# A change to a kernel

A Trainium2 kernel in raw Bass. Each change is traced through the code before it is run; then its result is given, and at the end why.

## The inputs

The reference program's inputs, by name, type and shape:

~~~text
x: float32 [2, 2048, 512]
itok_B_0_15: int32 [2]
itok_B_0_7: int32 [2]
L0_cond_down_W: float32 [128, 512]
L0_cond_down_b: float32 [128]
L0_cond_up_W: float32 [512, 128]
L0_cond_up_b: float32 [512]
L0_cond_expert_W: float32 [16, 128, 128]
L0_cond_expert_b: float32 [16, 128]
L0_cond_domain_emb: float32 [16, 128]
L0_cond_ln_gamma: float32 [512]
L0_cond_ln_beta: float32 [512]
L1_cond_Wi: float32 [8, 512, 2048]
L1_cond_bi: float32 [8, 2048]
L1_cond_Wo: float32 [8, 2048, 512]
L1_cond_bo: float32 [8, 512]
L1_cond_gamma: float32 [8, 512]
L1_cond_beta: float32 [8, 512]
~~~

## The kernel

This version passes the check below. Parts that the changes do not touch are left out, as marked.

~~~python
from contextlib import ExitStack
import concourse.bass as bass
from concourse import mybir
ALU = mybir.AluOpType
ACT = mybir.ActivationFunctionType
F32 = mybir.dt.float32
F32R = mybir.dt.float32r
I32 = mybir.dt.int32
P = 128
BATCH, SEQ, D = 2, 2048, 512
A = 128
FF = 2048
E0, E1 = 16, 8
EPS0, EPS1 = 1e-5, 1e-12
TOK = 512
SUB = TOK // P
HALF = TOK // 2
KD = D // P
CH = FF // P
BLK = 32
TILES = BATCH * SEQ // TOK
PER_BATCH = SEQ // TOK
WI_AHEAD, WO_AHEAD = 4, 2
WI_RING, WO_RING, H_RING = 4, 4, 4
UP_AT, NORM_AT, TURN_AT, SPLIT_AT = (4, 6, 8, 10), (5, 7, 9, 11), (6, 8, 10, 12), (7, 9, 11, 13)
WARM = (4, 2)
EARLY = 4
LATE = 6
def adapter_ffn(nc, xT_d, x_d, ids_d, down_d, upW_d, exp_d, vec0_d, w_d, bi_d, vec1_d, out_d):
    with ExitStack() as ctx:
        def sb(name, shape, dt=F32):
            return ctx.enter_context(nc.sbuf_tensor(name, shape, dt))
        def sem(name):
            return ctx.enter_context(nc.semaphore(name))
        w_raw = sb("w_raw", [P, CH, 2, D])
        wi = sb("wi", [P, WI_RING, 2, KD, P], F32R)
        wo = sb("wo", [P, WO_RING, 2, D], F32R)
        x1t = [sb(f"x1t{i}", [P, 2, KD, TOK], F32R) for i in range(2)]
        rows = sb("rows", [P, 2, SUB, D])
        h = sb("h", [P, H_RING, 2, TOK], F32R)
        xt_raw = sb("xt_raw", [P, KD, TOK])
        xt = sb("xt", [P, 2, 2, TOK], F32R)
        hid = sb("hid", [P, 2, TOK], F32R)
        down_w = sb("down_w", [P, 2, KD, A], F32R)
        up_w = sb("up_w", [P, 2, D], F32R)
        exp_t = w_raw[:, CH - 1, 0, 0:A]
# ... lines 47 to 49 left out
        bi_now = sb("bi_now", [P, 2, CH])
        down_raw = sb("down_raw", [P, D])
        up_raw = rows[:, 1, 0, :]
        exp_raw = sb("exp_raw", [P, BATCH, 2 * A + 3])
        down_b = exp_raw[:, 0, A:A + 1]
        exp_off = [fold_w[:, b, 1, 0:A] for b in range(BATCH)]
        ident = sb("ident", [P, P])
        up_b = sb("up_b", [P, BATCH, D])
        vec0 = sb("vec0", [P, 2, D])
        g0, be0 = vec0[:, 0, :], vec0[:, 1, :]
        vec1 = sb("vec1", [P, BATCH, 3, D])
        bi = sb("bi", [P, BATCH, CH])
        hid_b = sb("hid_b", [P, BATCH])
        flags = sb("flags", [1, 2 * BATCH])
        ones = rows[:, 1, 1, 0:P]
        up_b_raw = rows[:, 1, 3, :]
        fold_copy = [rows[:, 1, 1 + b, :] for b in range(BATCH)]
        valid = sb("valid", [P, 3, BATCH])
        ids = sb("ids", [1, 4, BATCH], I32)
        idx = sb("idx", [1, 2, BATCH], I32)
        warm = sb("warm", [P, 1])
        neghalf = sb("neghalf", [P, 1])
        stats = [sb(f"stats{i}", [P, SUB, 6]) for i in range(2)]
        mv = [sb(f"mv{i}", [P, SUB, 2]) for i in range(2)]
        var = [sb(f"var{i}", [P, SUB]) for i in range(2)]
        rstd = [sb(f"rstd{i}", [P, SUB]) for i in range(2)]
        ps_h = ctx.enter_context(nc.psum_tensor("ps_h", [P, 2, TOK], F32))
        acc = ctx.enter_context(nc.psum_tensor("acc", [P, SUB, D], F32))
        ps0 = ctx.enter_context(nc.psum_tensor("ps0", [P, 2, TOK], F32))
        def xt_part(u, k):
            return xt[:, k % 2, :, :]
        def fold_bank(b):
            return ps0[:, 0, :] if b else ps_h[:, 1, :]
        def first_gelu(s):
            return w_raw[:, CH - 1, 1, s * P:(s + 1) * P]
        def first_expert(s):
            return w_raw[:, CH - 2, 0, s * P:(s + 1) * P]
        def half(j):
            return slice(j // 2 * HALF, (j // 2 + 1) * HALF)
        def pair(j):
            return slice(j % 2 * 2, j % 2 * 2 + 2)
        def h_slot(t, c):
            return x1t[0][:, :, c - CH + 2, :] if t == TILES - 1 and c >= CH - 2 else h[:, c % H_RING, :, :]
        def wo_slot(t, c):
            return x1t[0][:, :, c - CH + KD, :] if t == TILES - 1 and c >= CH - 2 else wo[:, c % WO_RING, :, :]
        def hidden_bank(t, c):
            return acc[:, c - 2, :] if isinstance(t, int) and t == 0 and c in (2, 3) else ps_h[:, c % 2, :]
        ids_landed = sem("ids_landed")
        exp_hi, exp_off_ready, act_step = sem("exp_hi"), sem("exp_off_ready"), sem("act_step")
        ones_ready, exp_t_ready, hid_b_ready = sem("ones_ready"), sem("exp_t_ready"), sem("hid_b_ready")
        hid_first, mid_done, mid_ready = sem("hid_first"), sem("mid_done"), sem("mid_ready")
        valid_ready = sem("valid_ready")
        flags_ready, flags_spread = sem("flags_ready"), sem("flags_spread")
        down_landed, up_landed, up_b_landed = sem("down_landed"), sem("up_landed"), sem("up_b_landed")
        bias_copied = sem("bias_copied")
        fold_copied = sem("fold_copied")
        exp_landed = [sem(f"exp_landed{b}") for b in range(BATCH)]
        fold_exp_landed = sem("fold_exp_landed")
        gamma_landed, beta_landed = sem("gamma_landed"), sem("beta_landed")
        wi_first = [sem(f"wi_first{c}") for c in range(EARLY)]
        bi_landed = [sem(f"bi_landed{b}") for b in range(BATCH)]
        ffn_landed = [sem(f"ffn_landed{b}") for b in range(BATCH)]
        xt_first = [sem(f"xt_first{k}") for k in range(KD)]
# ... lines 113 to 130 left out
        down_done = sem("down_done")
# ... lines 132 to 144 left out
        res_ready = sem("res_ready")
        def wait(eng, s, value):
            if not isinstance(value, int) or value > 0:
                eng.wait_ge(s, value)
        def ahead(t, bt, bu, c):
            return (t, bt, c) if c < CH else (t + 1, bu, c - CH)
        def for_tiles(tile):
            for t in range(TILES):
                tile(t, t % 2, t // PER_BATCH, (t + 1) // PER_BATCH if t + 1 < TILES else None)
        block = ctx.enter_context(nc.Block())
        @block.sync
        def _(sp):
            sp.dma_start(ids[:, 0:2, :], ids_d.rearrange("p (i b) -> p i b", b=BATCH)).then_inc(ids_landed, 16)
            sp.wait_ge(idx_ready, 1)
            e0 = [sp.value_load(idx[0:1, 0, b:b + 1], min_val=0, max_val=E0 - 1) for b in range(1)]
            sp.dma_start(exp_raw[:, 0, 0:A + 3], exp_d[e0[0], :, 0:A + 3]).then_inc(exp_landed[0], 16)
            sp.dma_start(up_b_raw, vec0_d[:, 0, :]).then_inc(up_b_landed, 16)
            sp.dma_start(up_raw, upW_d).then_inc(up_landed, 16)
            def first_xt(j):
                sp.dma_start(xt_raw[:, pair(j), half(j)], xT_d[0, :, pair(j), half(j)]).then_inc(xt_first[j], 16)
            def first_rows(s):
                sp.dma_start(rows[:, 0, s, :], x_d[0, s, :, :]).then_inc(rows_landed[s], 16)
            first_rows(0)
            first_rows(1)
            sp.dma_start(vec0[:, 0, :], vec0_d[:, 1, :]).then_inc(gamma_landed, 16)
            first_xt(2)
            first_xt(3)
            sp.dma_start(vec0[:, 1, :], vec0_d[:, 2, :]).then_inc(beta_landed, 16)
            sp.dma_start(exp_raw[:, 0, A + 3:], exp_d[e0[0], :, A + 3:]).then_inc(fold_exp_landed, 16)
            first_rows(2)
            first_rows(3)
            sp.wait_ge(idx_ready, 2)
            e1 = [sp.value_load(idx[0:1, 1, b:b + 1], min_val=0, max_val=E1 - 1) for b in range(BATCH)]
            def load_w(b, c):
                sp.dma_start(w_raw[:, c, :, :], w_d[e1[b], c, :, :, :]).then_inc(w_landed[c], 16)
            def load_ffn(b):
                sp.dma_start(vec1[:, b, :, :], vec1_d[e1[b], :, :, :].to_broadcast([P, 3, D])).then_inc(ffn_landed[b], 16)
            for c in range(EARLY):
                sp.dma_start(w_raw[:, c, 0, :], w_d[e1[0], c, :, 0, :]).then_inc(wi_first[c], 16)
            e01 = sp.value_load(idx[0:1, 0, 1:2], min_val=0, max_val=E0 - 1)
            sp.dma_start(exp_raw[:, 1, A + 1:], exp_d[e01, :, A + 1:]).then_inc(exp_landed[1], 16)
            for b in range(BATCH):
                sp.dma_start(bi[:, b, :], bi_d[e1[b], :, :]).then_inc(bi_landed[b], 16)
            for c in (0, 1):
                sp.dma_start(w_raw[:, c, 1, :], w_d[e1[0], c, :, 1, :]).then_inc(w_landed[c], 16)
            sp.wait_ge(down_done, KD)
            sp.dma_start(xt_raw[:, :, :], xT_d[1, :, :, :]).then_inc(xt_landed, 16)
            for c in range(2, EARLY):
                sp.dma_start(w_raw[:, c, 1, :], w_d[e1[0], c, :, 1, :]).then_inc(w_landed[c], 16)
            for c in range(EARLY, 8):
                load_w(0, c)
# ... lines 196 to 202 left out
            sp.wait_ge(up_w_ready, 1)
            sp.wait_ge(valid_ready, 1)
            sp.wait_ge(fold_done, 2)
            sp.wait_ge(up_b_ready, 2)
            sp.wait_ge(fold_split, 2)
            for s in range(SUB):
                sp.wait_ge(xb_ready, s + 1)
                sp.dma_start(rows[:, 1, s, :], x_d[1, s, :, :]).then_inc(rows_landed[s], 16)
            load_ffn(1)
            def load_xt(u):
                sp.wait_ge(xt_split, KD * (u - 1))
                sp.dma_start(xt_raw[:, :, :], xT_d[u, :, :, :]).then_inc(xt_landed, 16)
            def store_y(t, s, parity):
                sp.wait_ge(y_ready, SUB * t + s + 1)
                sp.dma_start(out_d[t, s, :, :], rows[:, parity, s, :]).then_inc(y_stored[s], 16)
            def load_rows(u, s, parity):
                sp.wait_ge(y_stored[s], 16 * (u - 1))
                sp.dma_start(rows[:, parity, s, :], x_d[u, s, :, :]).then_inc(rows_landed[s], 16)
            def turn(t, parity, xt_too):
                if xt_too:
                    load_xt(t + 2)
                store_y(t - 1, 0, 1 - parity)
                for s in range(1, SUB):
                    store_y(t - 1, s, 1 - parity)
                    load_rows(t + 1, s - 1, 1 - parity)
                load_rows(t + 1, SUB - 1, 1 - parity)
# ... lines 229 to 240 left out
            for s in range(SUB):
                sp.wait_ge(y_stored[s], 16 * TILES)
        @block.gpsimd
        def _(pool):
# ... lines 245 to 249 left out
            def wi_rest(t, c):
                pool.wait_ge(wi_hi, CH * t + c + 1)
                slot = wi[:, c % WI_RING, :, :, :]
                pool.tensor_tensor(slot[:, 1], w_raw[:, c, 0, :].rearrange("p (k i) -> p k i", k=KD),
                                   slot[:, 0].bitcast(F32), ALU.subtract).then_inc(wi_lo, 1)
            def wo_rest(t, c):
                pool.wait_ge(wo_hi, CH * t + c + 1)
                slot = wo_slot(t, c)
                pool.tensor_tensor(slot[:, 1], w_raw[:, c, 1, :], slot[:, 0].bitcast(F32),
                                   ALU.subtract).then_inc(wo_lo, 1)
            def inverse_root(blk, t, s):
                pool.wait_ge(var_ready[blk], SUB * t + s + 1)
                pool.tensor_tensor(rstd[blk][:, s:s + 1], var[blk][:, s:s + 1], neghalf[:, :],
                                   ALU.pow).then_inc(rstd_ready[blk], 1)
            def add_up_bias(u, bu, s, parity):
                pool.wait_ge(rows_landed[s], 16 * (u + 1))
                pool.sem_inc(rows_seen, 1)
                r = rows[:, parity, s, :]
                pool.tensor_tensor(r, r, up_b[:, bu, :], ALU.add).then_inc(xb_ready, 1)
            def add_out_bias(u, bu, s, parity):
                pool.wait_ge(turned, SUB * u + s + 1)
                pool.sem_inc(turned_seen, 1)
                r = rows[:, parity, s, :]
                pool.tensor_tensor(r, r, vec1[:, bu, 0, :], ALU.add).then_inc(res_ready, 1)
            pool.wait_ge(valid_ready, 1)
            pool.wait_ge(const_ready, 3)
            for b in range(BATCH):
                pool.tensor_scalar(exp_off[b], ident[:, :], valid[:, 1, b:b + 1], None, ALU.mult).then_inc(exp_off_ready, 1)
            def add_raw_bias(s):
                pool.wait_ge(rows_landed[s], 16)
                pool.sem_inc(rows_seen, 1)
                pool.wait_ge(xb_ready, s)
                r = rows[:, 0, s, :]
                pool.tensor_tensor(r, r, up_b_raw, ALU.add).then_inc(xb_ready, 1)
            def up_bias(b):
                pool.wait_ge(bias_copied, b + 1)
                pool.tensor_tensor(up_b[:, b, :], up_b[:, b, :], up_b_raw, ALU.add).then_inc(up_b_ready, 1)
            def expert_weights(b):
                pool.wait_ge(exp_hi, b + 1)
                pool.wait_ge(exp_off_ready, b + 1)
                pool.tensor_tensor(exp_w[b], exp_w[b], exp_off[b].bitcast(F32),
                                   ALU.add).then_inc(exp_w_ready, 1)
            def fold_rest(b):
                pool.wait_ge(fold_copied, b + 1)
                pool.tensor_tensor(fold_w[:, b, 1, :], fold_copy[b], fold_w[:, b, 0, :].bitcast(F32),
                                   ALU.subtract).then_inc(fold_split, 1)
            pool.wait_ge(up_b_landed, 16)
            add_raw_bias(1)
            inverse_root(0, 0, 0)
            add_raw_bias(2)
            expert_weights(0)
            inverse_root(0, 0, 1)
            wi_rest(0, 0)
            wi_rest(0, 1)
            add_raw_bias(3)
            expert_weights(1)
            wi_rest(0, 2)
            inverse_root(0, 0, 2)
            wi_rest(0, 3)
            inverse_root(0, 0, 3)
            wo_rest(0, 0)
            wo_rest(0, 1)
            up_bias(0)
            fold_rest(0)
            fold_rest(1)
            pool.wait_ge(ffn_landed[0], 16)
            def tile(t, parity, bt, bu):
                more = bu is not None
                for c in range(CH):
# ... lines 319 to 327 left out
                    if more and c in NORM_AT:
                        inverse_root(0, t + 1, NORM_AT.index(c))
                    if more or c + WO_AHEAD < CH:
                        wo_rest(*ahead(t, bt, bu, c + WO_AHEAD)[::2])
# ... lines 332 to 337 left out
                        pool.wait_ge(ffn_landed[1], 16)
            for_tiles(tile)
            t = TILES - 1
            for s in range(SUB):
                inverse_root(1, t, s)
        @block.scalar
        def _(act):
            act.dma_start(down_raw[:, :], down_d).then_inc(down_landed, 16)
            for j in (0, 1):
                act.dma_start(xt_raw[:, pair(j), half(j)], xT_d[0, :, pair(j), half(j)]).then_inc(xt_first[j], 16)
            act.wait_ge(const_ready, 2)
            act.activation(warm[:, :], neghalf[:, :], ACT.Gelu)
            def xt_round(u, k):
                act.wait_ge(xt_landed, 16 * u)
                act.wait_ge(down_done, KD * u + k - 1)
                act.activation(xt_part(u, k)[:, 0], xt_raw[:, k, :], ACT.Copy).then_inc(xt_hi, 1)
            def hidden_bias(b):
                act.wait_ge(valid_ready, 1)
                act.wait_ge(exp_landed[b], 16)
                act.activation(hid_b[:, b:b + 1], exp_raw[:, b, A + 1:A + 2], ACT.Identity, scale=valid[:, 0, b:b + 1],
                               bias=exp_raw[:, b, A + 2:A + 3]).then_inc(hid_b_ready, 1)
            def first_hidden(s):
                act.wait_ge(down_done, s // 2 * 2 + 2)
                act.activation(first_gelu(s), ps0[:, s // 2, s * P:(s + 1) * P], ACT.Gelu,
                               bias=down_b).then_inc(hid_first, 1)
            def first_mid(s):
                act.wait_ge(hid_b_ready, 1)
                act.wait_ge(mid_done, s + 1)
                act.activation(first_expert(s), ps_h[:, s % 2, 0:P], ACT.Identity,
                               bias=hid_b[:, 0:1]).then_inc(mid_ready, 1)
            def hidden(u):
                act.wait_ge(down_done, KD * (u + 1))
                act.activation(hid[:, 0, :], ps0[:, 0, :], ACT.Gelu, bias=down_b)
                act.activation(ps0[:, 0, :], ps0[:, 0, :], ACT.Gelu, bias=down_b).then_inc(hid_hi, 1)
            def fold_round(b):
                act.wait_ge(fold_done, b + 1)
                act.activation(fold_w[:, b, 0, :], fold_bank(b), ACT.Copy).then_inc(fold_hi, 1)
                act.activation(fold_copy[b], fold_bank(b), ACT.Copy).then_inc(fold_copied, 1)
            def x1t_round(u, s, parity):
                act.wait_ge(turned, SUB * u + s + 1)
                act.activation(x1t[parity][:, 0, :, s * P:(s + 1) * P],
                               ps0[:, s % 2, :].rearrange("p (k i) -> p k i", k=KD), ACT.Copy).then_inc(x1t_hi, 1)
            def wi_round(t, bt, c):
                if isinstance(t, int) and t == 0 and c < EARLY:
                    act.wait_ge(wi_first[c], 16)
                else:
                    act.wait_ge(w_landed[c], 16 * (bt + 1))
                wait(act, mm1_done, CH * t + c - WI_RING + 1)
                act.activation(wi[:, c % WI_RING, 0, :, :],
                               w_raw[:, c, 0, :].rearrange("p (k i) -> p k i", k=KD), ACT.Copy).then_inc(wi_hi, 1)
            def wo_round(t, bt, c):
                act.wait_ge(w_landed[c], 16 * (bt + 1))
                if t == TILES - 1 and c >= CH - 2:
                    act.wait_ge(mm1_done, CH * t)
                else:
                    wait(act, mm2_done, SUB * (CH * t + c - WO_RING + 1))
                act.activation(wo_slot(t, c)[:, 0, :], w_raw[:, c, 1, :], ACT.Copy).then_inc(wo_hi, 1)
            def gelu(t, c, parity):
                first = isinstance(t, int) and t == 0
                if c == 0 and first:
                    act.wait_ge(bi_landed[0], 16)
                elif c == 0:
                    act.wait_ge(bi_now_ready, t)
                act.wait_ge(mm1_done, CH * t + c + 1)
                bias = bi[:, 0, c:c + 1] if first else bi_now[:, parity, c:c + 1]
                bank = hidden_bank(t, c)
                act.activation(h_slot(t, c)[:, 0, :], bank, ACT.Gelu, bias=bias)
                act.activation(bank, bank, ACT.Gelu, bias=bias).then_inc(gelu_done, 1)
            def expert_scale(b, landed):
                act.wait_ge(valid_ready, 1)
                act.wait_ge(landed, 16)
                act.activation(exp_w[b], exp_raw[:, b, A + 3:], ACT.Identity,
                               scale=valid[:, 0, b:b + 1]).then_inc(exp_hi, 1)
            def expert_bias(b):
                wait(act, bias_done, b)
                act.wait_ge(hid_b_ready, b + 1)
                act.activation(exp_b[:, 0, :], hid_b[:, b:b + 1].to_broadcast([P, P]), ACT.Copy).then_inc(act_step, 1)
                act.wait_ge(act_step, b + 1)
                act.activation(exp_b[:, 1, :], exp_b[:, 0, :].bitcast(F32), ACT.Identity, scale=-1.0,
                               bias=hid_b[:, b:b + 1]).then_inc(exp_b_ready, 1)
            def copy_bias(b, bank):
                act.wait_ge(bias_done, b + 1)
                act.activation(up_b[:, b, :], bank, ACT.Copy).then_inc(bias_copied, 1)
            hidden_bias(0)
            first_hidden(0)
            first_hidden(1)
            first_mid(0)
            first_mid(1)
            expert_bias(0)
            first_hidden(2)
            first_hidden(3)
            first_mid(2)
            first_mid(3)
            expert_scale(0, fold_exp_landed)
            x1t_round(0, 0, 0)
            wi_round(0, 0, 0)
            wi_round(0, 0, 1)
            wi_round(0, 0, 2)
            x1t_round(0, 1, 0)
            fold_round(0)
            wi_round(0, 0, 3)
            hidden_bias(1)
            expert_scale(1, exp_landed[1])
            fold_round(1)
            copy_bias(0, ps0[:, 1, :])
            expert_bias(1)
            for c in range(WO_AHEAD):
                wo_round(0, 0, c)
            x1t_round(0, 2, 0)
            x1t_round(0, 3, 0)
            xt_round(1, 0)
            xt_round(1, 1)
            for c in range(EARLY):
                gelu(0, c, 0)
            copy_bias(1, ps0[:, 1, :])
            def tile(t, parity, bt, bu):
                more = bu is not None
                for c in range(CH):
                    if more and c in SPLIT_AT:
                        x1t_round(t + 1, SPLIT_AT.index(c), 1 - parity)
                    if more and c in (0, 1) and not (isinstance(t, int) and t == 0 and c == 0):
                        xt_round(t + 1, 2 * c)
# ... lines 460 to 472 left out
            for_tiles(tile)
        @block.vector
        def _(dve):
            steps = [0]
            def step(ins):
                steps[0] += 1
                ins.then_inc(setup_step, 1)
                dve.wait_ge(setup_step, steps[0])
            dve.memset(ones, 1.0).then_inc(ones_ready, 1)
            dve.wait_ge(ids_landed, 16)
            dve.tensor_scalar(idx[:, 0, :], ids[:, 0, :], 0.0, float(E0 - 1), ALU.max, ALU.min).then_inc(idx_ready, 1)
            step(dve.tensor_scalar(ids[:, 2, :], ids[:, 1, :], 0.0, float(E1), ALU.is_lt, ALU.mult))
            step(dve.tensor_tensor(ids[:, 3, :], ids[:, 1, :], ids[:, 2, :], ALU.add))
            dve.tensor_scalar(idx[:, 1, :], ids[:, 3, :], 0.0, float(E1 - 1), ALU.max, ALU.min).then_inc(idx_ready, 1)
            is_valid, is_not = flags[:, 0:BATCH], flags[:, BATCH:2 * BATCH]
            step(dve.tensor_scalar(is_valid, ids[:, 0, :], 0.0, None, ALU.is_ge))
            step(dve.tensor_scalar(is_not, ids[:, 0, :], float(E0), None, ALU.is_lt))
            step(dve.tensor_tensor(is_valid, is_valid, is_not, ALU.mult))
            dve.tensor_scalar(is_not, is_valid, -1.0, 1.0, ALU.mult, ALU.add).then_inc(flags_ready, 1)
            def split(dst_hi, dst_lo, src):
                step(dve.tensor_copy(dst_hi, src))
                step(dve.tensor_tensor(dst_lo, src, dst_hi.bitcast(F32), ALU.subtract))
            def chunks(a, n=KD):
                return a.rearrange("p (k i) -> p k i", k=n)
            def xt_rest(u, k):
                dve.wait_ge(xt_hi, KD * (u - 1) + k + 1)
                part = xt_part(u, k)
                dve.tensor_tensor(part[:, 1], xt_raw[:, k, :], part[:, 0].bitcast(F32),
                                  ALU.subtract).then_inc(xt_split, 1)
            def hid_rest(u):
                dve.wait_ge(hid_hi, u)
                dve.tensor_tensor(hid[:, 1, :], ps0[:, 0, :], hid[:, 0, :].bitcast(F32),
                                  ALU.subtract).then_inc(hid_split, 1)
            def normalize(blk, t, subs, part, row, gamma, beta, eps, done):
# ... lines 507 to 525 left out
            def adapter_sum(u, s, parity, bank):
                r = rows[:, parity, s, :]
                dve.wait_ge(up_done, SUB * u + s + 1)
                dve.wait_ge(xb_ready, SUB * u + s + 1)
                dve.tensor_tensor(bank, bank, r, ALU.add).then_inc(sum_ready[0], 1)
            def adapter_rows(u, subs, parity, bank):
                normalize(0, u, subs, bank, lambda s: rows[:, parity, s, :], g0, be0, EPS0, x1_ready)
            def turn_blocks(u, s, parity):
                dve.wait_ge(x1_ready, SUB * u + s + 1)
                for q in range(P // BLK):
                    for g in range(P // BLK):
                        src = chunks(rows[q * BLK:(q + 1) * BLK, parity, s, :])[:, :, g * BLK:(g + 1) * BLK]
                        dst = chunks(ps0[g * BLK:(g + 1) * BLK, s % 2, :])[:, :, q * BLK:(q + 1) * BLK]
                        last = dve.transpose(dst, src)
                last.then_inc(turned, 1)
            def x1t_rest(u, s, parity):
                dve.wait_ge(x1t_hi, SUB * u + s + 1)
                part = x1t[parity][:, :, :, s * P:(s + 1) * P]
                dve.tensor_tensor(part[:, 1], chunks(ps0[:, s % 2, :]), part[:, 0].bitcast(F32),
                                  ALU.subtract).then_inc(x1t_split, 1)
            def h_rest(t, c):
                dve.wait_ge(gelu_done, CH * t + c + 1)
                dve.tensor_tensor(h_slot(t, c)[:, 1, :], hidden_bank(t, c), h_slot(t, c)[:, 0, :].bitcast(F32),
                                  ALU.subtract).then_inc(h_split, 1)
            def take_acc(t, s, parity):
                if isinstance(t, int) and t == TILES - 1:
                    dve.wait_ge(mm2_done, SUB * (CH * t + CH - LATE) + (s + 1) * LATE + (s == 0))
                else:
                    dve.wait_ge(mm2_done, SUB * (CH * t + CH - 1) + s + 1)
                dve.wait_ge(res_ready, SUB * t + s + 1)
                r = rows[:, parity, s, :]
                to = acc[:, s, :] if isinstance(t, int) and t == TILES - 1 else r
                dve.tensor_tensor(to, acc[:, s, :], r, ALU.add).then_inc(sum_ready[1], 1)
            def out_rows(t, bt, subs, parity):
                row = lambda s: rows[:, parity, s, :]
                normalize(1, t, subs, row, row, vec1[:, bt, 1, :], vec1[:, bt, 2, :],
                          EPS1, y_ready)
            def last_stats(s):
                t = TILES - 1
                dve.wait_ge(sum_ready[1], SUB * t + s + 1)
                dve.bn_stats(stats[1][:, s, :], acc[:, s, :]).then_inc(stats_ready[1], 1)
                dve.wait_ge(stats_ready[1], SUB * t + s + 1)
                dve.bn_aggr(mv[1][:, s, :], stats[1][:, s, :]).then_inc(mv_ready[1], 1)
                dve.wait_ge(mv_ready[1], SUB * t + s + 1)
                dve.tensor_scalar(var[1][:, s:s + 1], mv[1][:, s, 1:2], EPS1, None, ALU.add).then_inc(var_ready[1], 1)
            def last_center(s):
                dve.scalar_tensor_tensor(out=acc[:, s, :], in0=acc[:, s, :], scalar=mv[1][:, s, 0:1],
                                         in1=vec1[:, BATCH - 1, 1, :], op0=ALU.subtract,
                                         op1=ALU.mult).then_inc(centered[1], 1)
            def last_scale(s):
                t = TILES - 1
                dve.wait_ge(centered[1], SUB * t + s + 1)
                dve.wait_ge(rstd_ready[1], SUB * t + s + 1)
                dve.scalar_tensor_tensor(out=rows[:, 1, s, :], in0=acc[:, s, :], scalar=rstd[1][:, s:s + 1],
                                         in1=vec1[:, BATCH - 1, 2, :], op0=ALU.mult, op1=ALU.add).then_inc(y_ready, 1)
            dve.wait_ge(down_landed, 16)
            step(dve.tensor_copy(down_w[:, 0, :, :], chunks(down_raw[:, :])))
            dve.tensor_tensor(down_w[:, 1, :, :], chunks(down_raw[:, :]), down_w[:, 0, :, :].bitcast(F32),
                              ALU.subtract).then_inc(down_w_ready, 1)
            dve.wait_ge(flags_spread, 1)
            dve.tensor_copy(valid[:, 0:2, :], ps0[:, 1, 0:2 * BATCH].rearrange("p (i b) -> p i b", b=BATCH)).then_inc(valid_ready, 1)
            dve.wait_ge(exp_landed[0], 16)
            dve.wait_ge(exp_off_ready, 1)
            dve.wait_ge(valid_ready, 1)
            dve.scalar_tensor_tensor(out=exp_t, in0=exp_raw[:, 0, 0:A], scalar=valid[:, 0, 0:1],
                                     in1=exp_off[0].bitcast(F32), op0=ALU.mult, op1=ALU.add).then_inc(exp_t_ready, 1)
            dve.wait_ge(up_landed, 16)
            step(dve.tensor_copy(up_w[:, 0, :], up_raw))
            dve.tensor_tensor(up_w[:, 1, :], up_raw, up_w[:, 0, :].bitcast(F32), ALU.subtract).then_inc(up_w_ready, 1)
            dve.wait_ge(up_b_landed, 16)
            dve.wait_ge(rows_landed[0], 16)
            dve.sem_inc(rows_seen, 1)
            dve.tensor_tensor(rows[:, 0, 0, :], rows[:, 0, 0, :], up_b_raw, ALU.add).then_inc(xb_ready, 1)
            def acc_part(s):
                return acc[:, s, :]
            def first_stats(s):
                dve.wait_ge(sum_ready[0], s + 1)
                dve.bn_stats(stats[0][:, s, :], acc[:, s, :]).then_inc(stats_ready[0], 1)
            def first_var(s):
                dve.wait_ge(stats_ready[0], s + 1)
                dve.bn_aggr(mv[0][:, s, :], stats[0][:, s, :]).then_inc(mv_ready[0], 1)
                dve.wait_ge(mv_ready[0], s + 1)
                dve.tensor_scalar(var[0][:, s:s + 1], mv[0][:, s, 1:2], EPS0, None, ALU.add).then_inc(var_ready[0], 1)
            def first_center(s):
                dve.scalar_tensor_tensor(out=acc[:, s, :], in0=acc[:, s, :], scalar=mv[0][:, s, 0:1], in1=g0,
                                         op0=ALU.subtract, op1=ALU.mult).then_inc(centered[0], 1)
            def first_scale(s):
                dve.wait_ge(centered[0], s + 1)
                dve.wait_ge(rstd_ready[0], s + 1)
                dve.scalar_tensor_tensor(out=rows[:, 0, s, :], in0=acc[:, s, :], scalar=rstd[0][:, s:s + 1], in1=be0,
                                         op0=ALU.mult, op1=ALU.add).then_inc(x1_ready, 1)
# ... lines 617 to 621 left out
            adapter_sum(0, 1, 0, acc_part(1))
            dve.wait_ge(beta_landed, 16)
            first_scale(0)
            first_stats(1)
# ... lines 626 to 683 left out
        def _(pe):
            def three(out, left, right, start, stop):
                pe.matmul(out, left[0], right[0], start=start, stop=False)
                pe.matmul(out, left[0], right[1], start=False, stop=False)
                return pe.matmul(out, left[1], right[0], start=False, stop=stop)
            def up_products(bank, c, parity, a, b):
                for k in range(KD):
                    last = three(bank[:, a:b], [wi[:, c % WI_RING, i, k, :] for i in (0, 1)],
                                 [x1t[parity][:, i, k, a:b] for i in (0, 1)], k == 0, k == KD - 1)
                return last
            def up_layer(t, c, parity):
                n = CH * t + c
                pe.wait_ge(wi_lo, n + 1)
                if c == 0:
                    pe.wait_ge(x1t_split, SUB * (t + 1))
                wait(pe, h_split, n - 1)
                up_products(ps_h[:, c % 2, :], c, parity, 0, TOK).then_inc(mm1_done, 1)
            def down_product(t, c, s):
                three(acc[:, s, :], [h_slot(t, c)[:, i, s * P:(s + 1) * P] for i in (0, 1)],
                      [wo_slot(t, c)[:, i, :] for i in (0, 1)], c == 0, c == CH - 1).then_inc(mm2_done, 1)
            def down_layer(t, c):
                n = CH * t + c
                pe.wait_ge(wo_lo, n + 1)
                pe.wait_ge(h_split, n + 1)
                first = isinstance(t, int) and t == 0 and c == 0
                for s in (2, 3, 0, 1) if first else range(SUB):
                    if first and s < 2:
                        pe.wait_ge(h_split, s + 3)
                    elif c == 0:
                        wait(pe, sum_ready[1], SUB * (t - 1) + s + 1)
                    down_product(t, c, s)
            def adapter_down(u, k):
                pe.wait_ge(xt_split, KD * (u - 1) + k + 1)
                if k == 0:
                    pe.wait_ge(x1t_split, SUB * u - 1)
                three(ps0[:, 0, :], [down_w[:, i, k, :] for i in (0, 1)], [xt_part(u, k)[:, i] for i in (0, 1)],
                      k == 0, k == KD - 1).then_inc(down_done, 1)
            def first_down(j):
                if j == 0:
                    pe.wait_ge(down_landed, 16)
                pe.wait_ge(xt_first[j], 16)
                for k in (j % 2 * 2, j % 2 * 2 + 1):
                    last = pe.matmul(ps0[:, j // 2, half(j)], down_raw[:, k * A:(k + 1) * A], xt_raw[:, k, half(j)],
                                     start=k == 0, stop=k == KD - 1)
                last.then_inc(down_done, 1)
            def first_mid(s):
                pe.wait_ge(exp_t_ready, 1)
                pe.wait_ge(hid_first, s + 1)
                wait(pe, mid_ready, s - 1)
                pe.matmul(ps_h[:, s % 2, 0:P], exp_t, first_gelu(s), start=True, stop=True).then_inc(mid_done, 1)
            def first_up(s):
                pe.wait_ge(up_landed, 16)
                pe.wait_ge(mid_ready, s + 1)
                pe.matmul(acc[:, s, :], first_expert(s), up_raw, start=True, stop=True).then_inc(up_done, 1)
            def fold_product(b):
                pe.wait_ge(exp_w_ready, b + 1)
                pe.wait_ge(up_landed, 16)
                pe.matmul(fold_bank(b), exp_w[b], up_raw, start=True, stop=True).then_inc(fold_done, 1)
            def bias_product(b, bank):
                pe.wait_ge(exp_b_ready, b + 1)
                pe.wait_ge(up_w_ready, 1)
                three(bank, [exp_b[:, i, :] for i in (0, 1)], [up_w[:, i, :] for i in (0, 1)],
                      True, True).then_inc(bias_done, 1)
            def first_early(s):
                bank, at = ps_h[:, 0, :], slice((s - 1) * P, (s + 1) * P)
                pe.wait_ge(wi_lo, 1)
                pe.wait_ge(x1t_hi, s + 1)
                for k in range(KD):
                    for i in (0, 1):
                        pe.matmul(bank[:, at], wi[:, 0, i, k, :], x1t[0][:, 0, k, at], start=k + i == 0, stop=False)
                pe.wait_ge(x1t_split, s + 1)
                for k in range(KD):
                    last = pe.matmul(bank[:, at], wi[:, 0, 0, k, :], x1t[0][:, 1, k, at], start=False, stop=k == KD - 1)
                return last
            def adapter_up(u, bu, s, bank):
                pe.wait_ge(hid_split, u)
                three(bank, [hid[:, i, s * P:(s + 1) * P] for i in (0, 1)],
                      [fold_w[:, bu, i, :] for i in (0, 1)], True, True).then_inc(up_done, 1)
            def turn(s):
                pe.wait_ge(x1_ready, s + 1)
                for k in range(KD):
                    last = pe.transpose(ps0[:, s % 2, k * P:(k + 1) * P], rows[:, 0, s, k * P:(k + 1) * P], ident[:, :])
                last.then_inc(turned, 1)
            def keep_warm(n, bank):
                for _ in range(n):
                    pe.matmul(bank[:, 0:P], ones, ones, start=True, stop=True)
            def early_products(c, s):
                pe.wait_ge(wi_lo, c + 1)
                return up_products(hidden_bank(0, c), c, 0, (s - 1) * P, (s + 1) * P)
            pe.wait_ge(ones_ready, 1)
            keep_warm(WARM[0], ps_h[:, 1, :])
            pe.wait_ge(flags_ready, 1)
            pe.matmul(ps0[:, 1, 0:2 * BATCH], ones[0:1, :], flags[:, :], start=True, stop=True).then_inc(flags_spread, 1)
            keep_warm(WARM[1], ps_h[:, 1, :])
            pe.wait_ge(const_ready, 3)
            first_down(0)
            first_down(1)
            first_mid(0)
            first_mid(1)
            first_up(0)
            first_up(1)
            pe.wait_ge(valid_ready, 1)
            first_down(2)
            first_down(3)
            first_mid(2)
            first_mid(3)
            turn(0)
            first_up(2)
            pe.wait_ge(mid_ready, SUB)
            fold_product(0)
            turn(1)
            first_up(3)
            first_early(1)
            pe.wait_ge(fold_copied, 1)
            early_products(1, 1)
            fold_product(1)
            bias_product(0, ps0[:, 1, :])
            early_products(2, 1)
            pe.wait_ge(fold_copied, 2)
# ... lines 803 to 847 left out
def kernel(x, itok_B_0_15, itok_B_0_7, L0_cond_down_W, L0_cond_down_b, L0_cond_up_W, L0_cond_up_b,
           L0_cond_expert_W, L0_cond_expert_b, L0_cond_domain_emb, L0_cond_ln_gamma, L0_cond_ln_beta,
           L1_cond_Wi, L1_cond_bi, L1_cond_Wo, L1_cond_bo, L1_cond_gamma, L1_cond_beta):
    import numpy as np
    import concourse.bacc as bacc
    from concourse.bass_utils import run_bass_kernel_spmd
    x = np.asarray(x)
    wi = np.asarray(L1_cond_Wi).reshape(E1, KD, P, CH, P).transpose(0, 3, 2, 1, 4).reshape(E1, CH, P, 1, D)
    wo = np.asarray(L1_cond_Wo).reshape(E1, CH, P, 1, D)
    arrays = {
        "xT": x.reshape(TILES, TOK, KD, P).transpose(0, 3, 2, 1),
        "x": x.reshape(TILES, SUB, P, D),
        "ids": np.concatenate([np.asarray(itok_B_0_15), np.asarray(itok_B_0_7)]).reshape(1, 2 * BATCH),
        "down": np.asarray(L0_cond_down_W).reshape(A, KD, P).transpose(2, 1, 0).reshape(P, KD * A),
        "up_w": np.asarray(L0_cond_up_W).T,
        "exp": np.concatenate([np.asarray(L0_cond_expert_W).transpose(0, 2, 1),
                               np.broadcast_to(np.asarray(L0_cond_down_b).reshape(1, A, 1), (E0, A, 1)),
                               np.asarray(L0_cond_expert_b).reshape(E0, A, 1),
                               np.asarray(L0_cond_domain_emb).reshape(E0, A, 1),
                               np.asarray(L0_cond_expert_W)], axis=2),
        "vec0": np.broadcast_to(np.stack([np.asarray(L0_cond_up_b), np.asarray(L0_cond_ln_gamma),
                                          np.asarray(L0_cond_ln_beta)]).reshape(1, 3, D), (P, 3, D)),
        "w": np.concatenate([wi, wo], axis=3),
        "bi": np.asarray(L1_cond_bi).reshape(E1, CH, P).transpose(0, 2, 1),
        "vec1": np.stack([np.asarray(L1_cond_bo), np.asarray(L1_cond_gamma),
                          np.asarray(L1_cond_beta)], axis=1).reshape(E1, 1, 3, D),
    }
    nc = bacc.Bacc("TRN2", target_bir_lowering=False, num_devices=1, dynamic_dma_scratch_size=1024)
    ins, args = {}, []
    for name, a in arrays.items():
        a = np.ascontiguousarray(a)
        ins[f"in_{name}"] = a
        args.append(nc.dram_tensor(f"in_{name}", a.shape, mybir.dt.from_np(a.dtype), kind="ExternalInput").ap())
    args.append(nc.dram_tensor("out", (TILES, SUB, P, D), F32, kind="ExternalOutput").ap())
# ... lines 882 to 885 left out
~~~

## The check

Each version is built for the chip and then run in the instruction-level simulator with its race detector on. The run must end, and the outputs must be finite and agree with the reference within bounds. A version can fail by a data race, a semaphore race, a deadlock, NaN or inf, wrong values, a read of memory that it has not written, or a refusal by the build. The simulator fills memory that was never written with NaN and refuses most reads of bytes that still belong to an earlier tile.

## Change 1, to the kernel above

~~~diff
--- before.py
+++ after.py
@@ -23,10 +23,10 @@
 WI_AHEAD, WO_AHEAD = 4, 2
 WI_RING, WO_RING, H_RING = 4, 4, 4
 UP_AT, NORM_AT, TURN_AT, SPLIT_AT = (4, 6, 8, 10), (5, 7, 9, 11), (6, 8, 10, 12), (7, 9, 11, 13)
-WARM = (4, 2)
+WARM = (5, 2)
 EARLY = 4
 LATE = 6
-def adapter_ffn(nc, xT_d, x_d, ids_d, down_d, upW_d, exp_d, vec0_d, w_d, bi_d, vec1_d, out_d):
+def adapter_ffn(nc, xT0_d, xT_d, x_d, ids_d, down_d, upW_d, exp_d, vec0_d, w_d, bi_d, vec1_d, out_d):
     with ExitStack() as ctx:
         def sb(name, shape, dt=F32):
             return ctx.enter_context(nc.sbuf_tensor(name, shape, dt))
@@ -60,11 +60,11 @@
         vec1 = sb("vec1", [P, BATCH, 3, D])
         bi = sb("bi", [P, BATCH, CH])
         hid_b = sb("hid_b", [P, BATCH])
-        flags = sb("flags", [1, 2 * BATCH])
         ones = rows[:, 1, 1, 0:P]
         up_b_raw = rows[:, 1, 3, :]
         fold_copy = [rows[:, 1, 1 + b, :] for b in range(BATCH)]
-        valid = sb("valid", [P, 3, BATCH])
+        flags = sb("flags", [P, 2 * BATCH])
+        valid = sb("valid", [P, 2, BATCH])
         ids = sb("ids", [1, 4, BATCH], I32)
         idx = sb("idx", [1, 2, BATCH], I32)
         warm = sb("warm", [P, 1])
@@ -84,10 +84,10 @@
             return w_raw[:, CH - 1, 1, s * P:(s + 1) * P]
         def first_expert(s):
             return w_raw[:, CH - 2, 0, s * P:(s + 1) * P]
-        def half(j):
-            return slice(j // 2 * HALF, (j // 2 + 1) * HALF)
-        def pair(j):
-            return slice(j % 2 * 2, j % 2 * 2 + 2)
+        def first_part(s):
+            return xt_raw.rearrange("p k t -> p (k t)")[:, s * D:(s + 1) * D]
+        def first_bank(s):
+            return ps0[:, s % 2, s * P:(s + 1) * P]
         def h_slot(t, c):
             return x1t[0][:, :, c - CH + 2, :] if t == TILES - 1 and c >= CH - 2 else h[:, c % H_RING, :, :]
         def wo_slot(t, c):
@@ -158,18 +158,16 @@
             sp.wait_ge(idx_ready, 1)
             e0 = [sp.value_load(idx[0:1, 0, b:b + 1], min_val=0, max_val=E0 - 1) for b in range(1)]
             sp.dma_start(exp_raw[:, 0, 0:A + 3], exp_d[e0[0], :, 0:A + 3]).then_inc(exp_landed[0], 16)
-            sp.dma_start(up_b_raw, vec0_d[:, 0, :]).then_inc(up_b_landed, 16)
-            sp.dma_start(up_raw, upW_d).then_inc(up_landed, 16)
-            def first_xt(j):
-                sp.dma_start(xt_raw[:, pair(j), half(j)], xT_d[0, :, pair(j), half(j)]).then_inc(xt_first[j], 16)
+            def first_xt(s):
+                sp.dma_start(first_part(s), xT0_d[s, :, :]).then_inc(xt_first[s], 16)
             def first_rows(s):
                 sp.dma_start(rows[:, 0, s, :], x_d[0, s, :, :]).then_inc(rows_landed[s], 16)
             first_rows(0)
             first_rows(1)
             sp.dma_start(vec0[:, 0, :], vec0_d[:, 1, :]).then_inc(gamma_landed, 16)
             first_xt(2)
+            sp.dma_start(vec0[:, 1, :], vec0_d[:, 2, :]).then_inc(beta_landed, 16)
             first_xt(3)
-            sp.dma_start(vec0[:, 1, :], vec0_d[:, 2, :]).then_inc(beta_landed, 16)
             sp.dma_start(exp_raw[:, 0, A + 3:], exp_d[e0[0], :, A + 3:]).then_inc(fold_exp_landed, 16)
             first_rows(2)
             first_rows(3)
@@ -179,10 +177,10 @@
                 sp.dma_start(w_raw[:, c, :, :], w_d[e1[b], c, :, :, :]).then_inc(w_landed[c], 16)
             def load_ffn(b):
                 sp.dma_start(vec1[:, b, :, :], vec1_d[e1[b], :, :, :].to_broadcast([P, 3, D])).then_inc(ffn_landed[b], 16)
+            e01 = sp.value_load(idx[0:1, 0, 1:2], min_val=0, max_val=E0 - 1)
+            sp.dma_start(exp_raw[:, 1, A + 1:], exp_d[e01, :, A + 1:]).then_inc(exp_landed[1], 16)
             for c in range(EARLY):
                 sp.dma_start(w_raw[:, c, 0, :], w_d[e1[0], c, :, 0, :]).then_inc(wi_first[c], 16)
-            e01 = sp.value_load(idx[0:1, 0, 1:2], min_val=0, max_val=E0 - 1)
-            sp.dma_start(exp_raw[:, 1, A + 1:], exp_d[e01, :, A + 1:]).then_inc(exp_landed[1], 16)
             for b in range(BATCH):
                 sp.dma_start(bi[:, b, :], bi_d[e1[b], :, :]).then_inc(bi_landed[b], 16)
             for c in (0, 1):
@@ -297,14 +295,14 @@
             add_raw_bias(1)
             inverse_root(0, 0, 0)
             add_raw_bias(2)
+            inverse_root(0, 0, 1)
             expert_weights(0)
-            inverse_root(0, 0, 1)
             wi_rest(0, 0)
+            expert_weights(1)
             wi_rest(0, 1)
             add_raw_bias(3)
-            expert_weights(1)
+            inverse_root(0, 0, 2)
             wi_rest(0, 2)
-            inverse_root(0, 0, 2)
             wi_rest(0, 3)
             inverse_root(0, 0, 3)
             wo_rest(0, 0)
@@ -344,7 +342,9 @@
         def _(act):
             act.dma_start(down_raw[:, :], down_d).then_inc(down_landed, 16)
             for j in (0, 1):
-                act.dma_start(xt_raw[:, pair(j), half(j)], xT_d[0, :, pair(j), half(j)]).then_inc(xt_first[j], 16)
+                act.dma_start(first_part(j), xT0_d[j, :, :]).then_inc(xt_first[j], 16)
+            act.dma_start(up_raw, upW_d).then_inc(up_landed, 16)
+            act.dma_start(up_b_raw, vec0_d[:, 0, :]).then_inc(up_b_landed, 16)
             act.wait_ge(const_ready, 2)
             act.activation(warm[:, :], neghalf[:, :], ACT.Gelu)
             def xt_round(u, k):
@@ -357,8 +357,8 @@
                 act.activation(hid_b[:, b:b + 1], exp_raw[:, b, A + 1:A + 2], ACT.Identity, scale=valid[:, 0, b:b + 1],
                                bias=exp_raw[:, b, A + 2:A + 3]).then_inc(hid_b_ready, 1)
             def first_hidden(s):
-                act.wait_ge(down_done, s // 2 * 2 + 2)
-                act.activation(first_gelu(s), ps0[:, s // 2, s * P:(s + 1) * P], ACT.Gelu,
+                act.wait_ge(down_done, s + 1)
+                act.activation(first_gelu(s), first_bank(s), ACT.Gelu,
                                bias=down_b).then_inc(hid_first, 1)
             def first_mid(s):
                 act.wait_ge(hid_b_ready, 1)
@@ -420,8 +420,8 @@
                 act.activation(up_b[:, b, :], bank, ACT.Copy).then_inc(bias_copied, 1)
             hidden_bias(0)
             first_hidden(0)
+            first_mid(0)
             first_hidden(1)
-            first_mid(0)
             first_mid(1)
             expert_bias(0)
             first_hidden(2)
@@ -431,13 +431,13 @@
             expert_scale(0, fold_exp_landed)
             x1t_round(0, 0, 0)
             wi_round(0, 0, 0)
+            hidden_bias(1)
+            expert_scale(1, exp_landed[1])
             wi_round(0, 0, 1)
+            x1t_round(0, 1, 0)
             wi_round(0, 0, 2)
-            x1t_round(0, 1, 0)
             fold_round(0)
             wi_round(0, 0, 3)
-            hidden_bias(1)
-            expert_scale(1, exp_landed[1])
             fold_round(1)
             copy_bias(0, ps0[:, 1, :])
             expert_bias(1)
@@ -479,12 +479,13 @@
                 ins.then_inc(setup_step, 1)
                 dve.wait_ge(setup_step, steps[0])
             dve.memset(ones, 1.0).then_inc(ones_ready, 1)
+            step(dve.memset(flags[:, :], 0.0))
             dve.wait_ge(ids_landed, 16)
             dve.tensor_scalar(idx[:, 0, :], ids[:, 0, :], 0.0, float(E0 - 1), ALU.max, ALU.min).then_inc(idx_ready, 1)
             step(dve.tensor_scalar(ids[:, 2, :], ids[:, 1, :], 0.0, float(E1), ALU.is_lt, ALU.mult))
             step(dve.tensor_tensor(ids[:, 3, :], ids[:, 1, :], ids[:, 2, :], ALU.add))
             dve.tensor_scalar(idx[:, 1, :], ids[:, 3, :], 0.0, float(E1 - 1), ALU.max, ALU.min).then_inc(idx_ready, 1)
-            is_valid, is_not = flags[:, 0:BATCH], flags[:, BATCH:2 * BATCH]
+            is_valid, is_not = flags[0:1, 0:BATCH], flags[0:1, BATCH:2 * BATCH]
             step(dve.tensor_scalar(is_valid, ids[:, 0, :], 0.0, None, ALU.is_ge))
             step(dve.tensor_scalar(is_not, ids[:, 0, :], float(E0), None, ALU.is_lt))
             step(dve.tensor_tensor(is_valid, is_valid, is_not, ALU.mult))
@@ -583,7 +584,7 @@
             dve.tensor_tensor(down_w[:, 1, :, :], chunks(down_raw[:, :]), down_w[:, 0, :, :].bitcast(F32),
                               ALU.subtract).then_inc(down_w_ready, 1)
             dve.wait_ge(flags_spread, 1)
-            dve.tensor_copy(valid[:, 0:2, :], ps0[:, 1, 0:2 * BATCH].rearrange("p (i b) -> p i b", b=BATCH)).then_inc(valid_ready, 1)
+            dve.tensor_copy(valid[:, :, :], ps0[:, 1, 0:2 * BATCH].rearrange("p (i b) -> p i b", b=BATCH)).then_inc(valid_ready, 1)
             dve.wait_ge(exp_landed[0], 16)
             dve.wait_ge(exp_off_ready, 1)
             dve.wait_ge(valid_ready, 1)
@@ -718,14 +719,16 @@
                     pe.wait_ge(x1t_split, SUB * u - 1)
                 three(ps0[:, 0, :], [down_w[:, i, k, :] for i in (0, 1)], [xt_part(u, k)[:, i] for i in (0, 1)],
                       k == 0, k == KD - 1).then_inc(down_done, 1)
-            def first_down(j):
-                if j == 0:
+            def first_down(s, ks=range(KD)):
+                if s == 0:
                     pe.wait_ge(down_landed, 16)
-                pe.wait_ge(xt_first[j], 16)
-                for k in (j % 2 * 2, j % 2 * 2 + 1):
-                    last = pe.matmul(ps0[:, j // 2, half(j)], down_raw[:, k * A:(k + 1) * A], xt_raw[:, k, half(j)],
+                pe.wait_ge(xt_first[s], 16)
+                wait(pe, hid_first, s - 1)
+                for k in ks:
+                    down = pe.matmul(first_bank(s), down_raw[:, k * A:(k + 1) * A], first_part(s)[:, k * P:(k + 1) * P],
                                      start=k == 0, stop=k == KD - 1)
-                last.then_inc(down_done, 1)
+                if k == KD - 1:
+                    down.then_inc(down_done, 1)
             def first_mid(s):
                 pe.wait_ge(exp_t_ready, 1)
                 pe.wait_ge(hid_first, s + 1)
@@ -773,16 +776,16 @@
             pe.wait_ge(ones_ready, 1)
             keep_warm(WARM[0], ps_h[:, 1, :])
             pe.wait_ge(flags_ready, 1)
-            pe.matmul(ps0[:, 1, 0:2 * BATCH], ones[0:1, :], flags[:, :], start=True, stop=True).then_inc(flags_spread, 1)
+            pe.matmul(ps0[:, 1, 0:2 * BATCH], ones, flags[:, :], start=True, stop=True).then_inc(flags_spread, 1)
             keep_warm(WARM[1], ps_h[:, 1, :])
             pe.wait_ge(const_ready, 3)
             first_down(0)
-            first_down(1)
+            first_down(1, (0, 1))
             first_mid(0)
+            first_down(1, (2, 3))
+            first_up(0)
             first_mid(1)
-            first_up(0)
             first_up(1)
-            pe.wait_ge(valid_ready, 1)
             first_down(2)
             first_down(3)
             first_mid(2)
@@ -855,6 +858,7 @@
     wi = np.asarray(L1_cond_Wi).reshape(E1, KD, P, CH, P).transpose(0, 3, 2, 1, 4).reshape(E1, CH, P, 1, D)
     wo = np.asarray(L1_cond_Wo).reshape(E1, CH, P, 1, D)
     arrays = {
+        "xT0": x.reshape(TILES, SUB, P, KD, P)[0].transpose(0, 3, 2, 1).reshape(SUB, P, D),
         "xT": x.reshape(TILES, TOK, KD, P).transpose(0, 3, 2, 1),
         "x": x.reshape(TILES, SUB, P, D),
         "ids": np.concatenate([np.asarray(itok_B_0_15), np.asarray(itok_B_0_7)]).reshape(1, 2 * BATCH),
~~~

### Trace

1. Hunks in order.
- `WARM` 4→5; new argument `xT0_d`.
- `flags` becomes [P,4]; `valid` becomes [P,2,2].
- `half`/`pair` give way to `first_part(s)` (`xt_raw` flat columns s·512..) and `first_bank(s)` (`ps0` bank s%2, columns s·128..).
- SP: the `up_b_raw` and `up_raw` loads leave; `first_xt` rewritten; the beta and `exp_raw[:,1]` loads move earlier.
- Pool: `inverse_root`, `expert_weights`, `wi_rest` reordered.
- ACT: loads of `first_part(0..1)`, `up_raw`, `up_b_raw`; `first_hidden` waits `down_done ≥ s+1`; `first_mid(0)` precedes `first_hidden(1)`; `hidden_bias(1)` and `expert_scale(1)` move earlier.
- DVE: memset of `flags`; row-0 views; copy into the whole of `valid`.
- PE: new `first_down(s, ks)`; flags matmul with full `ones`; new order; `pe.wait_ge(valid_ready, 1)` removed.
- Host: `xT0`.

2. Layout. `xT0[s, p, k·128+i] = x[token s·128+i, feature k·128+p]`, so `first_part(s)[:, k*P:(k+1)*P]` is [feature, token], and the output is [A, 128 tokens] of sub-tile s. The four parts cover flat columns 0..2047 once each. `xT0` comes first in `arrays`, matching the signature. The layout is right.

3. Flags matmul. `ones` is [128,128] and `flags` is [128,4]. Rows 1..127 are zeroed by `step(dve.memset(...))`, whose wait precedes the row-0 writes, and `flags_ready` follows them. The sum over partitions equals row 0. The printed code uses only `valid[:, 0]` and `valid[:, 1]`, which fit the smaller shape.

4. `down_done` counts. One increment per s, at k=3: 1, 2, 3, 4. The call `first_down(1, (0, 1))` ends at k=1 and adds nothing. The total of 4 = `KD` still releases SP's `sp.wait_ge(down_done, KD)`. The split group in `ps0` bank 1 has only `first_mid(0)` between its halves, and that writes `ps_h[:, 0]`, so its written-bits survive.

5. Bank reuse among the firsts. The banks are:
- s=0: bank 0, columns 0..127
- s=1: bank 1, columns 128..255
- s=2: bank 0, columns 256..383
- s=3: bank 1, columns 384..511

`wait(pe, hid_first, s - 1)` gives nothing for s=0 and s=1, 1 for s=2 and 2 for s=3. So s=2 follows ACT's read of bank 0 and s=3 follows ACT's read of s=1 in bank 1. `turn(0)` comes after `first_mid(3)`, which waits `hid_first ≥ 4`. These are ordered.

6. The removed wait. The flags matmul writes `ps0[:, 1, 0:4]`, and DVE reads it with `dve.tensor_copy(valid[:, :, :], ps0[:, 1, 0:2 * BATCH]...)`, raising `valid_ready`. Before the change, j=0,1 wrote bank 0, and `pe.wait_ge(valid_ready, 1)` stood before j=2, the first write into bank 1. Now s=1 is the first write into bank 1. Is it ordered after the DVE read?

PE waits between the flags matmul and `first_down(1, (0, 1))`:
- `const_ready ≥ 3`. Its increments are left out. Pool's first printed line after the gap is `pool.wait_ge(valid_ready, 1)`, and no printed line ties `const_ready` to the copy.
- `down_landed ≥ 16` and `xt_first[0] ≥ 16`, `xt_first[1] ≥ 16`. All three DMAs are issued at the head of ACT's stream, before any ACT wait.
- `wait(pe, hid_first, 0)` emits nothing, since the value is not above 0.

None of these follows `valid_ready`. The first PE wait that does is `exp_t_ready` in `first_mid(0)`, which comes after the k=0 and k=1 matmuls of s=1.

7. Can the two overlap in time? The DVE copy sits behind `dve.wait_ge(down_landed, 16)` and two operations on `down_raw` of 512 columns each. PE is released by the same `down_landed`, runs four matmuls for s=0, and starts on bank 1 once `xt_first[1]` has landed, the third DMA on ACT's queue. Both reach bank 1 shortly after the same events. The bytes are disjoint: columns 0..3 against 128..255, on all 128 partitions, so every quadrant is shared. The Trainium skill, "PSUM — Partial Sum Buffer", states that a TensorE write and a VectorE read in one bank × quadrant collide even at disjoint columns, and that guarding must go by bank, not by address. `start=True` clears bits and not data, so the flag values themselves stay. Finding: an unordered PE write and DVE read in `ps0` bank 1.

8. Deadlock in the opening PE/ACT order? PE `first_down(0)` → ACT `first_hidden(0)` (needs 1) → PE `first_mid(0)` → ACT `first_mid(0)` (`mid_done ≥ 1`) → PE finishes s=1 (`down_done` 2) → ACT `first_hidden(1)` → PE `first_mid(1)`. `first_up(0)` needs `mid_ready ≥ 1`, given earlier. s=2 and s=3 need `hid_first` 1 and 2, both raised already. `exp_t_ready` needs `exp_off_ready`, which Pool raises after `valid_ready`. No cycle forms.

9. Moved ACT and Pool work. `hidden_bias(1)` and `expert_scale(1)` wait `exp_landed[1] ≥ 16`, whose DMA SP issues after `idx_ready ≥ 2`, with no compute wait. `hid_b_ready` counts 1 then 2; `first_mid` waits for 1 after `hidden_bias(0)` on the same engine. Pool `expert_weights(1)` needs `exp_hi ≥ 2`; ACT reaches `expert_scale(1)` after `x1t_round(0,0,0)` and `wi_round(0,0,0)`, which need `turned ≥ 1` and `wi_first[0]`. `turned ≥ 1` rests on `inverse_root(0,0,0)`, earlier in Pool's order. `x1t_round(0,1,0)` needs `turn(1)`, behind `fold_product(0)` (`exp_w_ready ≥ 1`) and `x1_ready ≥ 2` (`inverse_root(0,0,1)`), both ahead of `wi_rest(0,2)` on Pool. The DVE order for these sub-tiles is left out (lines 617–621, 626–683), as are the definitions of `exp_w`, `fold_w` and `exp_b`.

10. Does `inverse_root(0,0,2)` before `wi_rest(0,2)` block? It needs `var_ready[0] ≥ 3`, from `first_up(2)` and `xb_ready ≥ 3`. `first_up(2)` needs `turn(0)` and `mid_ready ≥ 3`, and neither needs `wi_lo`. The printed lines show no cycle.

11. Moved DMAs. `up_raw` and `up_b_raw` keep their own semaphores, and every printed reader waits for 16. `up_raw` is `rows[:,1,0]`, `up_b_raw` is `rows[:,1,3]` and `ones` is `rows[:,1,1,0:128]`, all disjoint. These are plain fp32 copies, legal from ACT. SBUF barely changes in size.

12. Weighing. Layout, counts and ordering close everywhere except step 6–7. The missing order between `first_down(1, (0, 1))` and the copy into `valid` exists on every schedule, lies at the very start of the kernel, and is met before any reordering in steps 9–10 could stall. What is uncertain is whether the detector judges disjoint columns of one bank as a conflict; the check names bank conflicts among data races. The forecast is a data race on `ps0` bank 1.

Verdict before the run: it fails with a data race (chance of passing: 17 in 100).

### Result

The version failed with a data race.

~~~text
PsumBankConflict: PSUM bank conflict (core 0): PE WRITE(ps0) and the earlier DVE READ(ps0) both use PSUM bank 7, partitions 0-31, and nothing orders them: the earlier instruction is DVE instruction #13 and engine PE is only synchronized with DVE instructions through #10.
Prior Instruction I-2760 : DVE TensorCopy wait:S[flags_spread]>=1 out=[dt.float32@valid_set:[[4, 128], [1, 4]]] in=[dt.float32@ps0_set+512:[[1024, 128], [1, 4]]]  update:S[valid_ready]++1
Current Instruction I-4560 :  PE Matmult wait:S[xt_first1]>=16 out=[dt.float32@ps0_set+640:[[1024, 128], [1, 128]]] in=[dt.float32@xt_raw_set+512:[[2048, 128], [1, 128]], dt.float32@down_raw_set:[[512, 128], [1, 128]]] start_tensor_calc=True stop_tensor_calc=False tile_size=(128, 128) tile_position=(0, 0) 
~~~

## Trying a fix

Steps 6 and 7 found this fault: the PE `Matmult` waiting for `xt_first1` writes `ps0` bank 1, PSUM bank 7, while DVE instruction #13 copies the flags. PE knows DVE only through #10. `valid_ready` must precede the first half of sub-tile 1.

~~~diff
--- before.py
+++ after.py
@@ -781,4 +781,5 @@
             pe.wait_ge(const_ready, 3)
             first_down(0)
+            pe.wait_ge(valid_ready, 1)
             first_down(1, (0, 1))
             first_mid(0)
~~~

The increment of `valid_ready` rides on the DVE copy itself, so every later PE write to bank 1 follows the read. The copy needs only `flags_spread`, `down_landed` and earlier DVE work, all independent of `first_down(1)`, so no cycle forms. The semaphore has one printed increment, and `first_down(0)` stays ahead of the wait. The remaining risk is a second fault in the moved ACT and Pool work, where the placement of `exp_w` is left out. Chance of passing: 84 in 100.

The patched version passed the check.

The passing run confirms that the wait orders the pair and that the moved ACT and Pool work ends without a deadlock in the simulator; the patched version was not run on a chip. The patch cures the fault. It takes back one removal, but stands six PE calls ahead of the old wait's place before `first_down(2)`, and gives up the overlap of sub-tile 1's first half with the copy. The wait could equally stand inside `first_down` for s = 1.

## Why change 1 failed

The Trainium skill, "PSUM — Partial Sum Buffer", decides the case: two engines must not use one bank × quadrant unordered, even at disjoint columns. Before the change, `pe.wait_ge(valid_ready, 1)` stood ahead of j=2, the first write there after the flags matmul. On a chip, that page gives status 1004 and mostly wrong data for a colliding reader, so an overlap could corrupt `valid` (not run).

The trace in hindsight. One remark in step 12 is false: the check as printed lists a data race among the failures but does not name bank conflicts; only the message shows that they are reported. Steps 6 and 7 hold and decided the case, by listing PE's waits up to `first_down(1, (0, 1))` and applying the rule by bank.

Step 6 rested on left-out lines for `const_ready`; the message settles that it gives no order with the copy. Step 12's doubt about disjoint columns is settled: the detector reports by bank. Steps 9 and 10 rested on left-out DVE order and definitions; the patched version keeps those reorderings and ends in the simulator. The trace named no second fault.

To carry over. When a change remaps matmul outputs to other PSUM banks or removes a PE wait, find for each bank × quadrant the first new PE write and the semaphore that orders it after the last VectorE or ScalarE access there; disjoint columns of the same quadrant do not count as separation.
